# A change to a kernel

A Trainium2 kernel in raw Bass. Each change is traced through the code before it is run; then its result is given, and at the end why.

## The inputs

From the reference program:

~~~python
kernel_name = 'mk_xattn_ffn_d1_seqx_r2_847cc9'
~~~

The reference program's inputs, by name, type and shape:

~~~text
x: float32 [8, 512, 512]
ctx_1024: float32 [8, 512, 512]
mask_BxSxS2_bk1: bool [8, 512, 512]
L0_xattn_W_merge: float32 [512, 512]
L0_xattn_b_merge: float32 [512]
L0_ffn_clip_x: float32 [1]
L0_ffn_clip_down: float32 [1]
L0_ffn_w_gate: float32 [1408, 512]
L0_ffn_w_up: float32 [1408, 512]
L0_ffn_w_down: float32 [512, 1408]
~~~

## The kernel

This version passes the check below. Parts that the changes do not touch are left out, as marked.

~~~python
from contextlib import ExitStack
import concourse.bass as bass
from concourse import mybir
F32 = mybir.dt.float32
F32R = mybir.dt.float32r
F16 = mybir.dt.float16
BF16 = mybir.dt.bfloat16
U8 = mybir.dt.uint8
I8 = mybir.dt.int8
ALU = mybir.AluOpType
ACT = mybir.ActivationFunctionType
AX_X = mybir.AxisListType.X
ALL_MAX = bass.bass_isa.ReduceOp.max
P = 128
LOWEST = -3.0e38
MASKED = -2.0 ** 100
ROUND = 12582912.0
QMAX = 127.0
EPS = 1e-5
def cross_attention_ffn(nc, x, context, mask, w_merge, b_merge, clip_x, clip_down,
                        w_gate, w_up, w_down, out):
    B, L, D = x.shape
    I = w_gate.shape[0]
    T = L // P
    NI = I // P
    SCALE = float(D) ** -0.5
    DA = (NI + 1) // 2
# ... lines 28 to 32 left out
    x1_dram = nc.dram_tensor("x1_dram", (B, P, T * D), F32, kind="Internal").ap()
    h_dram = nc.dram_tensor("h_dram", (B, P, NI * L), F32, kind="Internal").ap()
    d_scale_dram = nc.dram_tensor("d_scale_dram", (T, P), F32, kind="Internal").ap()
    with ExitStack() as whole:
        def keep(name, shape, dt):
            return whole.enter_context(nc.sbuf_tensor(name, shape, dt))
# ... lines 39 to 51 left out
        x_back = whole.enter_context(nc.semaphore("x_back"))
        x_free = [whole.enter_context(nc.semaphore(f"x_free{i}")) for i in range(3)]
        def attention():
            with ExitStack() as ctx:
                def sb(name, shape, dt):
                    return ctx.enter_context(nc.sbuf_tensor(name, shape, dt))
                def pb(name, shape, dt):
                    return ctx.enter_context(nc.psum_tensor(name, shape, dt))
                def sem(name):
                    return ctx.enter_context(nc.semaphore(name))
# ... lines 62 to 74 left out
                WCOLS = max(4 * D, 2 * D + I)
# ... lines 76 to 127 left out
                def loads_of_x(n):
                    return 16 * (n // 3 + (n % 3 != 0))
                def c_loaded(n):
                    return 16 * (n // 2 + n % 2)
                def gu_tiles(n):
                    first = 3 * (n // 2) + 2 * (n % 2)
                    return range(first, min(first + 2 - n % 2, NI)) if n < B - 1 else range(0)
                def down_tile(n):
                    return n // 2 if n % 2 else None
                def gu_columns(n, g, i):
                    tiles = gu_tiles(n)
                    at = (g * len(tiles) + i - tiles[0]) * D
                    return slice(at, at + D)
                def down_columns(n):
                    at = 2 * len(gu_tiles(n)) * D
                    return slice(at, at + I)
                def w_columns(n):
                    return 2 * len(gu_tiles(n)) * D + (I if n % 2 else 0)
                def w_banks(n):
                    gu = [(g, i) for g in range(2) for i in gu_tiles(n)]
                    half = [("d", 0, DA), ("d", DA, NI)] if n % 2 else []
                    if not gu:
                        return [None, None, *half]
                    return [("gu", g, i) for g, i in gu] + half
                def through(n, count):
                    return sum(count(m) for m in range(n + 1))
                def banks_used(n):
                    return sum(b is not None for b in w_banks(n))
                def w_count(n, k):
                    return through(n - 1, banks_used) + sum(b is not None for b in w_banks(n)[:k + 1])
                def parts(n):
                    return (len(gu_tiles(n)) > 0) + n % 2
                def rounds(n):
                    return 2 * len(gu_tiles(n)) + n % 2
                def w_loads(n):
                    return 16 * (2 * (len(gu_tiles(n)) > 0) + n % 2)
# ... lines 164 to 166 left out
                def _(sp):
                    def load_c(n):
                        sp.dma_start(cx[n % 2][:], ctx_t[n]).then_inc(c_in[n % 2], 16)
                    def load_x(n):
                        sp.dma_start(xs[n % 3][:], x_t[n]).then_inc(x_in[n % 3], 16)
                    def load_mask(n):
                        sp.dma_start(mk[:], mask_t[n]).then_inc(mask_in, 16)
                    def load_w(n):
                        tiles = gu_tiles(n)
                        if len(tiles):
                            for g, w in enumerate((w_gate, w_up)):
                                at = gu_columns(n, g, tiles[0]).start
                                sp.dma_start(
                                    wst[:, at:at + len(tiles) * D].rearrange("p (t d) -> p t d", d=D),
                                    w[tiles[0] * P:(tiles[-1] + 1) * P, :].rearrange("(t p) d -> p t d", p=P)).then_inc(w_in, 16)
                        if n % 2:
                            r = down_tile(n)
                            sp.dma_start(wst[:, down_columns(n)], w_down[r * P:(r + 1) * P, :]).then_inc(w_in, 16)
                    def store_x1(n, t):
                        sp.wait_ge(x1_made, T * n + t + 1)
                        sp.dma_start(x1_dram[n].rearrange("p (t d) -> p t d", t=T)[:, t, :],
                                     xs[n % 3][:, t, :]).then_inc(x_free[n % 3], 16)
                    def store_scale(n):
                        r = down_tile(n)
                        sp.wait_ge(w_step, through(n, parts))
                        with nc.allow_non_contiguous_dma(reason="scales of a few rows"):
                            sp.dma_start(d_scale_dram[r].rearrange("(p a) -> p a", a=1),
                                         d_step[:, r:r + 1]).then_inc(scale_stored, 16)
# ... lines 195 to 238 left out
                def _(gp):
                    def make_mneg(n):
                        gp.wait_ge(mask_in, 16 * (n + 1))
                        if n:
                            gp.wait_ge(masked, T * n)
                        nc.gpsimd.tensor_scalar(mneg[:], mk[:], MASKED, None, ALU.mult).then_inc(mneg_made, 1)
                    def make_rstd1(n):
                        if n == 0:
                            for t in range(T):
                                gp.wait_ge(var1, t + 1)
                                nc.gpsimd.tensor_tensor(rstd1[:, t:t + 1], ve1[:, t:t + 1], minus_half[:, t:t + 1],
                                                        ALU.pow).then_inc(rstd1_made, 1)
                        else:
                            gp.wait_ge(var1, T + n)
                            nc.gpsimd.tensor_tensor(rstd1[:], ve1[:], minus_half[:], ALU.pow).then_inc(rstd1_made, 1)
                    def make_rstd2(m):
                        gp.wait_ge(var2, m + 1)
                        nc.gpsimd.tensor_tensor(ln2[:, m, 4 * T:5 * T], ve2[:, m, :], minus_half[:],
                                                ALU.pow).then_inc(rstd2_made, 1)
                    def add_bias(n):
                        if n == 0:
                            gp.wait_ge(const_in, 48)
                        for t in range(T):
                            gp.wait_ge(q_ready, T * n + t + 1)
                            nc.gpsimd.tensor_tensor(xs[n % 3][:, t, :], xs[n % 3][:, t, :], bias[:],
                                                    ALU.add).then_inc(resid_ready, 1)
                    def make_c_lo(n):
                        gp.wait_ge(c_hid, n + 1)
                        nc.gpsimd.tensor_tensor(c_lo[:], cx[n % 2][:], c_hi[:].bitcast(F32), ALU.subtract).then_inc(c_ready, 1)
                    nc.gpsimd.memset(minus_half[:], -0.5).then_inc(consts, 1)
                    nc.gpsimd.memset(ident[:], 0.0).then_inc(consts, 1)
                    gp.wait_ge(consts, 2)
                    nc.gpsimd.affine_select(out=ident[:], in_=ident[:], compare_op=ALU.not_equal, fill=1.0,
                                            base=0, pattern=[[-1, P]], channel_multiplier=1).then_inc(consts, 1)
                    gp.wait_ge(consts, 3)
                    nc.gpsimd.tensor_copy(ident16[:], ident[:]).then_inc(consts, 1)
                    make_rstd1(0)
                    make_mneg(0)
                    for n in range(B):
                        add_bias(n)
                        if n < B - 1:
                            make_rstd1(n + 1)
                            make_mneg(n + 1)
                        make_c_lo(n)
                        if n:
                            make_rstd2(n - 1)
                    make_rstd2(B - 1)
                @block.scalar
                def _(act):
                    def transposed_hi(n, g):
                        act.wait_ge(t_done, 2 * T * n + g + 1)
                        if n and g in (0, T):
                            act.wait_ge(s_done, T * n)
                        dst = cT_hi if g < T else qT_hi
                        r = slice(g % T * P, (g % T + 1) * P)
                        nc.scalar.activation(dst[:, :, r], tr[g % 4][:].rearrange("p (h l) -> p h l", h=T),
                                             ACT.Copy).then_inc(t_hi, 1)
                    def exps(n, t):
                        act.wait_ge(nmaxed, T * n + t + 1)
                        nc.scalar.activation(probs[t % 3][:], probs[t % 3][:], ACT.Exp, bias=nmax[:, t:t + 1],
                                             scale=SCALE, accum_out=rsum[:, t:t + 1]).then_inc(exped, 1)
                    def probs_hi(n, t):
                        act.wait_ge(rinved, T * n + t + 1)
                        if n and t == 0:
                            act.wait_ge(g_done, T * n)
                        nc.scalar.activation(p_hi[:, t, :], probs[t % 3][:], ACT.Copy,
                                             scale=rinv[:, t:t + 1]).then_inc(p_hid, 1)
                    def mixed_hi(n, k):
                        act.wait_ge(g_done, T * n + k + 1)
                        if n and k == 0:
                            act.wait_ge(o_done, T * n)
                        nc.scalar.activation(g_hi[:, k, :], mm[k][:], ACT.Copy).then_inc(g_hid, 1)
                    def merge_hi(k):
                        act.wait_ge(wm_done, k + 1)
                        nc.scalar.activation(wm_hi[:, k, :], tr[k][:], ACT.Copy).then_inc(wm_hid, 1)
                    def norm1(n, t):
                        act.wait_ge(nmr1_made, n + T if n else t + 1)
                        if n and t == 0:
                            act.wait_ge(t_done, 2 * T * n)
                        nc.scalar.activation(qn[:, t, :], xs[n % 3][:, t, :], ACT.Identity, bias=nmr1[:, t:t + 1],
                                             scale=rstd1[:, t:t + 1]).then_inc(q_ready, 1)
                    def context_hi(n):
                        if n:
                            act.wait_ge(c_in[n % 2], c_loaded(n))
                            act.wait_ge(o_done, T * n)
                        else:
                            for t in range(T):
                                act.wait_ge(c0_in[t], 16)
                        nc.scalar.activation(c_hi[:], cx[n % 2][:], ACT.Copy).then_inc(c_hid, 1)
                    def weights_round(n):
                        act.wait_ge(w_inved, through(n, parts))
# ... lines 330 to 340 left out
                    def weights_out(n, k):
# ... lines 342 to 347 left out
                        if kind == "gu":
                            nc.scalar.activation(gu_T[:, a, :, b * P:(b + 1) * P],
                                                 held[:, 0:D].rearrange("p (h r) -> p h r", h=T),
                                                 ACT.Copy).then_inc(w_out, 1)
                        else:
                            r = down_tile(n)
                            nc.scalar.activation(wd_T[:, a:b, r * P:(r + 1) * P],
                                                 held[:, 0:(b - a) * P].rearrange("p (i r) -> p i r", r=P),
                                                 ACT.Copy).then_inc(w_out, 1)
                    act.wait_ge(consts, 4)
                    nc.scalar.activation(expc[:, 0:1], minus_half[:, 0:1], ACT.Exp).then_inc(warmed, 1)
# ... lines 359 to 408 left out
                def _(dve):
                    def transposed_lo(n, g):
                        dve.wait_ge(t_hi, 2 * T * n + g + 1)
                        hi, lo = (cT_hi, cT_lo) if g < T else (qT_hi, qT_lo)
                        r = slice(g % T * P, (g % T + 1) * P)
                        nc.vector.tensor_tensor(lo[:, :, r], tr[g % 4][:].rearrange("p (h l) -> p h l", h=T),
                                                hi[:, :, r].bitcast(F32), ALU.subtract).then_inc(t_lo, 1)
                    def merge_lo(k):
                        dve.wait_ge(wm_hid, k + 1)
                        nc.vector.tensor_tensor(wm_lo[:, k, :], tr[k][:], wm_hi[:, k, :].bitcast(F32),
                                                ALU.subtract).then_inc(wm_ready, 1)
                    def first_norm(t):
                        dve.wait_ge(x0_in[t], 16)
                        nc.vector.bn_stats(st1[:, t, :], xs[0][:, t, :]).then_inc(stat1, 1)
                        dve.wait_ge(stat1, t + 1)
                        nc.vector.bn_aggr(mv1[:, t, :], st1[:, t, :]).then_inc(mean1, 1)
                        dve.wait_ge(mean1, t + 1)
                        nc.vector.tensor_scalar_add(ve1[:, t:t + 1], mv1[:, t, 1:2], EPS).then_inc(var1, 1)
                    def first_bias(t):
                        dve.wait_ge(rstd1_made, t + 1)
                        nc.vector.scalar_tensor_tensor(nmr1[:, t:t + 1], mv1[:, t, 0:1], -1.0, rstd1[:, t:t + 1], ALU.mult,
                                                       ALU.mult).then_inc(nmr1_made, 1)
                    def row_stats1(n, a, b):
                        if a == 0:
                            dve.wait_ge(x_in[n % 3], loads_of_x(n))
                        for t in range(a, b):
                            nc.vector.bn_stats(st1[:, t, :], xs[n % 3][:, t, :]).then_inc(stat1, 1)
                        if b < T:
                            return
                        dve.wait_ge(stat1, T * (n + 1))
                        for t in range(T):
                            nc.vector.bn_aggr(mv1[:, t, :], st1[:, t, :]).then_inc(mean1, 1)
                        dve.wait_ge(mean1, T * (n + 1))
                        nc.vector.tensor_scalar_add(ve1[:], mv1[:, :, 1], EPS).then_inc(var1, 1)
                    def row_bias1(n):
                        dve.wait_ge(rstd1_made, n + T)
                        dve.wait_ge(q_ready, T * n)
                        nc.vector.scalar_tensor_tensor(nmr1[:], mv1[:, :, 0], -1.0, rstd1[:], ALU.mult,
                                                       ALU.mult).then_inc(nmr1_made, 1)
                    def mask_and_max(n, t):
                        dve.wait_ge(s_done, T * n + t + 1)
                        if t == 0:
                            dve.wait_ge(mneg_made, n + 1)
                        if t >= 3:
                            dve.wait_ge(p_ready, T * n + t - 2)
                        nc.vector.tensor_tensor_reduce(
                            out=probs[t % 3][:], in0=mm[t][:], in1=mneg[:, t, :], scale=1.0, scalar=LOWEST,
                            op0=ALU.add, op1=ALU.max, accum_out=rmax[:, t:t + 1]).then_inc(masked, 1)
                        dve.wait_ge(masked, T * n + t + 1)
                        nc.vector.tensor_scalar(nmax[:, t:t + 1], rmax[:, t:t + 1], -SCALE, None,
                                                ALU.mult).then_inc(nmaxed, 1)
                    def invert_sum(n, t):
                        dve.wait_ge(exped, T * n + t + 1)
                        nc.vector.reciprocal(rinv[:, t:t + 1], rsum[:, t:t + 1]).then_inc(rinved, 1)
                    def probs_lo(n, t):
                        dve.wait_ge(p_hid, T * n + t + 1)
                        nc.vector.scalar_tensor_tensor(p_lo[:, t, :], probs[t % 3][:], rinv[:, t:t + 1],
                                                       p_hi[:, t, :].bitcast(F32), ALU.mult,
                                                       ALU.subtract).then_inc(p_ready, 1)
                    def add_residual(m, k):
                        dve.wait_ge(o_done, T * m + k + 1)
                        dve.wait_ge(resid_ready, T * m + k + 1)
                        nc.vector.tensor_tensor_reduce(
                            out=xs[m % 3][:, k, :], in0=mm[k][:], in1=xs[m % 3][:, k, :], scale=1.0, scalar=LOWEST,
                            op0=ALU.add, op1=ALU.max, accum_out=ln2[:, m, 2 * T + k:2 * T + k + 1]).then_inc(x1_made, 1)
                    def row_stats2(m, k):
                        dve.wait_ge(x1_made, T * m + k + 1)
                        nc.vector.bn_stats(st2[:, k, :], xs[m % 3][:, k, :]).then_inc(stat2, 1)
                    def row_min2(m, k):
                        nc.vector.tensor_reduce(ln2[:, m, 3 * T + k:3 * T + k + 1], xs[m % 3][:, k, :], AX_X,
                                                ALU.min).then_inc(min2, 1)
                    def means(m):
                        return ln2[:, m, 0:2 * T].rearrange("p (t two) -> p t two", two=2)
                    def aggregate2(m, k):
                        dve.wait_ge(stat2, T * m + k + 1)
                        nc.vector.bn_aggr(ln2[:, m, 2 * k:2 * k + 2], st2[:, k, :]).then_inc(row2_made, 1)
                    def variances2(m):
                        dve.wait_ge(row2_made, T * (m + 1))
                        nc.vector.tensor_scalar_add(ve2[:, m, :], means(m)[:, :, 1], EPS).then_inc(var2, 1)
                    def mixed_lo(n, k):
                        dve.wait_ge(g_hid, T * n + k + 1)
                        nc.vector.tensor_tensor(g_lo[:, k, :], mm[k][:], g_hi[:, k, :].bitcast(F32),
                                                ALU.subtract).then_inc(g_ready, 1)
# ... lines 492 to 518 left out
                    def weights16(n):
                        dve.wait_ge(w_rounded, through(n, rounds))
                        cols = slice(0, w_columns(n))
                        nc.vector.tensor_copy(wst16[:, cols], w8[:, cols]).then_inc(w16, 1)
                    def clip_factors():
                        dve.wait_ge(clip_exp, 1)
                        nc.vector.tensor_scalar_add(expc[:], expc[:], 1.0).then_inc(clip_add, 1)
                        dve.wait_ge(clip_add, 1)
                        nc.vector.reciprocal(sig127[:], expc[:]).then_inc(clip_rec, 1)
                        dve.wait_ge(clip_rec, 1)
                        nc.vector.tensor_scalar(sig127[:], sig127[:], 1.0 / QMAX, None, ALU.mult).then_inc(clip_made, 1)
# ... lines 530 to 624 left out
                @block.tensor
                def _(pe):
                    def transposes(n, g):
                        if g < T:
                            if n == 0:
                                pe.wait_ge(c0_in[g], 16)
                            else:
                                pe.wait_ge(c_in[n % 2], c_loaded(n))
                                if n == 1:
                                    pe.wait_ge(wm_ready, g + 1)
                                elif w_banks(n - 2)[g] is not None:
                                    pe.wait_ge(w_out, w_count(n - 2, g))
                            src = cx[n % 2]
                        else:
                            pe.wait_ge(q_ready, T * n + g - T + 1)
                            pe.wait_ge(t_lo, 2 * T * n + g - T + 1)
                            src = qn
                        for h in range(T):
                            last = nc.tensor.transpose(tr[g % 4][:, h * P:(h + 1) * P],
                                                       src[:, g % T, h * P:(h + 1) * P], ident[:])
                        last.then_inc(t_done, 1)
                    def product(bank, a_hi, a_lo, b_hi, b_lo, m, done, split=None, before=0):
                        cols = slice(m * P, (m + 1) * P)
                        for t in range(T):
                            if m == 0 and split is not None:
                                pe.wait_ge(split, before + t + 1)
                            nc.tensor.matmul(bank[:], a_hi[:, t, cols], b_hi[:, t, :], start=t == 0, stop=False)
                            nc.tensor.matmul(bank[:], a_hi[:, t, cols], b_lo[:, t, :], start=False, stop=False)
                            last = nc.tensor.matmul(bank[:], a_lo[:, t, cols], b_hi[:, t, :], start=False,
                                                    stop=t == T - 1)
                        last.then_inc(done, 1)
                    def scores(n, k):
                        if n:
                            pe.wait_ge(g_ready, T * (n - 1) + k + 1)
                        pe.wait_ge(t_lo, 2 * T * n + T + k + 1)
                        product(mm[k], qT_hi, qT_lo, cT_hi, cT_lo, k, s_done)
                    def merged(m, k):
                        if k == 0:
                            pe.wait_ge(c_ready, m + 1)
                        if m < B - 1:
                            pe.wait_ge(masked, T * (m + 1) + k + 1)
                        product(mm[k], c_hi, c_lo, g_hi, g_lo, k, o_done, g_ready, T * m)
                    def mixed(n, k):
                        if n:
                            pe.wait_ge(x1_made, T * (n - 1) + k + 1)
                        elif k == 0:
                            pe.wait_ge(wm_ready, T)
                        product(mm[k], p_hi, p_lo, wm_hi, wm_lo, k, g_done, p_ready, T * n)
                    def weights(n, k):
                        bank = w_banks(n)[k]
                        if bank is None:
                            return
                        pe.wait_ge(w16, n + 1)
                        if n < B - 1:
                            pe.wait_ge(t_lo, 2 * T * (n + 1) + T + k + 1)
                        elif w_banks(n - 1)[k] is not None:
                            pe.wait_ge(w_out, w_count(n - 1, k))
                        held = tr[k][:].bitcast(F16)
                        kind, a, b = bank
# ... lines 684 to 687 left out
                        for h in range(blocks):
                            last = nc.tensor.transpose(held[:, h * P:(h + 1) * P],
                                                       wst16[:, at + h * P:at + (h + 1) * P], ident16[:])
                        last.then_inc(w_done, 1)
                    def merge_transpose(k):
                        if k == 0:
                            pe.wait_ge(wm_in, 16)
                        for o in range(T):
                            last = nc.tensor.transpose(tr[k][:, o * P:(o + 1) * P],
                                                       xs[2][:, o, k * P:(k + 1) * P], ident[:])
                        last.then_inc(wm_done, 1)
                    pe.wait_ge(consts, 4)
                    for g in range(T):
                        transposes(0, g)
# ... lines 702 to 730 left out
        def ffn():
            SLOTS = 5
            SPILL = B - SLOTS
            MAXED = ((0, 2, 4), (2, 4, 5), (4, 6, 7), (6, 8, 8), (8, NI - 1, NI - 1), (NI - 1, NI, NI - 1))
            NM = len(MAXED)
            PIECES = ((0, 1), (1, 3), (3, 6), (6, NI))
            NP = len(PIECES)
            with ExitStack() as ctx:
                def sb(name, shape, dt):
                    return ctx.enter_context(nc.sbuf_tensor(name, shape, dt))
                def pb(name, shape, dt):
                    return ctx.enter_context(nc.psum_tensor(name, shape, dt))
                def sem(name):
                    return ctx.enter_context(nc.semaphore(name))
                hid = sb("hid", [P, SLOTS + 1, NI * L], F32)
# ... lines 746 to 751 left out
                SILU_AT = [i % 2 for i in range(NI - 1)] + [(NI - 1) % 2 if NI % 2 == 0 else 2]
# ... lines 753 to 770 left out
                gu = [pb(f"gu{i}", [P, 512], F32) for i in range(6)]
                tp = [pb(f"tp{i}", [P, 512], F32) for i in range(2)]
                yb = [*gu, *tp]
                x_in = [sem("fx_in0"), sem("fx_in1")]
                far_made = sem("far_made")
                top_made, top_turned, top_found, top_spread, top_back = (
                    sem("top_made"), sem("top_turned"), sem("top_found"), sem("top_spread"), sem("top_back"))
                top_all, scaled, inverted, q_set, mul_set = (
                    sem("top_all"), sem("scaled"), sem("inverted"), sem("q_set"), sem("mul_set"))
                own_affine = sem("own_affine")
                affine, ints, turned, xT_out = sem("affine"), sem("ints"), sem("turned"), sem("xT_out")
                gate_done, up_done, silu_done, hidden = (
                    sem("gate_done"), sem("up_done"), sem("silu_done"), sem("hidden"))
                hmaxed, hrun, slot_free, slot_back = sem("hmaxed"), sem("hrun"), sem("slot_free"), [sem(f"slot_back{i}") for i in range(SPILL)]
                h_rounded, h_int, down_done = sem("h_rounded"), sem("h_int"), sem("down_done")
                r_in, stored = [sem(f"r_in{i}") for i in range(4)], [sem(f"stored{i}") for i in range(4)]
                y_scaled, y_added, pool_end = sem("y_scaled"), sem("y_added"), sem("pool_end")
                warmed = sem("f_warmed")
                passed = sem("f_passed")
                block = ctx.enter_context(nc.Block())
                mean = ln2[:, :, 0:2 * T].rearrange("p b (t two) -> p b t two", two=2)[:, :, :, 0]
                rstd = ln2[:, :, 4 * T:5 * T]
                def rows(a):
                    return a[:].rearrange("p (b t) -> p b t", t=T)
                def static(n, k):
                    return isinstance(n, int) and n == k
                def times(n, p, k=16):
                    return k * ((n - p) // 2 + 1) if isinstance(n, int) else (k // 2) * (n + 2 - p)
                def slot2(s):
                    return (s + SPILL - 2) % SLOTS
                batch2 = [B - 2, B - 1, *range(SPILL, B - 2), *range(SPILL)]
                assert all(slot2(s) == batch2[s] % SLOTS for s in range(SLOTS))
                def steps(engine, step, peel):
                    for n in range(peel):
                        step(n, n % 2)
                    with engine.Fori(0, (B - 2 * peel) // 2) as j:
                        step(2 * j + peel, peel % 2)
                        step(2 * j + peel + 1, (peel + 1) % 2)
                    for n in range(B - peel, B):
                        step(n, n % 2)
                @block.sync
                def _(sp):
                    sp.sem_inc(slot_free, 16 * SLOTS)
                    def load(b, p, done):
                        sp.dma_start(xr[p][:], x1_dram[b].rearrange("p (t d) -> p t d", t=T)).then_inc(done[p], 16)
                    sp.wait_ge(x_free[2], 64 * len(range(2, B, 3)))
                    sp.wait_ge(x_free[1], 64 * len(range(1, B, 3)))
                    load(1, 1, x_in)
                    for b in range(SPILL):
                        for n in (2 * b, 2 * b + 1):
                            sp.wait_ge(affine, T * (n + 1))
                            if n == 0:
                                sp.wait_ge(own_affine, T // 2)
                            load(n + 2, n % 2, x_in)
                        sp.wait_ge(hrun, b + 1)
                        sp.dma_start(h_dram[b], hid[:, b, :]).then_inc(slot_free, 16)
                        sp.wait_ge(slot_free, 16 * (SLOTS + b + 1))
                    def load_residual(s):
                        sp.dma_start(ring[s % 4][:], x1_dram[batch2[s]].rearrange("p (t d) -> p t d", t=T)).then_inc(r_in[s % 4], 16)
                    sp.wait_ge(hidden, NI * B)
                    load_residual(2)
                    load_residual(3)
                    for s in range(B):
                        if s < SPILL:
                            sp.wait_ge(h_rounded, NP * (s + 1))
                            sp.dma_start(hid[:, slot2(s), :], h_dram[s]).then_inc(slot_back[s], 16)
                        if 0 < s <= B - 4:
                            sp.wait_ge(stored[(s - 1) % 4], 16 * ((s - 1) // 4 + 1))
                            load_residual(s + 3)
                        if s < B - 1:
                            sp.wait_ge(y_added, T * (s + 1))
                            sp.dma_start(out_t[batch2[s]], ring[s % 4][:]).then_inc(stored[s % 4], 16)
                        else:
                            for t in range(T):
                                sp.wait_ge(y_added, T * s + t + 1)
                                sp.dma_start(out_t[batch2[s]][:, t, :], ring[s % 4][:, t, :]).then_inc(stored[s % 4], 16)
                    for i in range(3):
                        sp.wait_ge(stored[i], 32)
                    sp.wait_ge(stored[3], 16 * (T + 1))
                @block.gpsimd
                def _(gp):
                    gp.wait_ge(hrun, B)
                    nc.gpsimd.partition_all_reduce(top[:], hmax[:, NM:NM + 1], P, ALL_MAX).then_inc(top_all, 1)
                    gp.wait_ge(top_all, 1)
                    nc.gpsimd.tensor_tensor(done0[:], top[:], top[:], ALU.mult).then_inc(pool_end, 1)
                @block.scalar
                def _(act):
                    def layer_norm(b, p):
                        if static(b, 0):
                            act.wait_ge(x_back, 16)
                            act.wait_ge(q_set, 2)
                        else:
                            act.wait_ge(x_in[p], times(b, p) - 16 * (1 - p))
                            act.wait_ge(ints, 2 * b)
                        for t in range(T // 2 if static(b, 0) else T):
                            nc.scalar.activation(y8[:, t, :], xr[p][:, t, :], ACT.Identity,
                                                 bias=q_add[:, bass.ds(T * b + t, 1)],
                                                 scale=q_mul[:, bass.ds(T * b + t, 1)]).then_inc(
                                                     affine, 2 if static(b, 0) else 1)
                    def take_xT(b, p):
                        for g in range(1 if static(b, 0) else 2):
                            act.wait_ge(turned, 2 * b + g + 1)
                            nc.scalar.activation(xT[p][:, 2 * g:2 * g + 2, :].rearrange("p h l -> p (h l)"),
                                                 tp[g][:].bitcast(F16), ACT.Copy).then_inc(xT_out, 1)
                    def take_gate(b, i):
                        act.wait_ge(gate_done, NI * b + i + 1)
                        if not static(b, 0) or i >= 2:
                            act.wait_ge(hidden, NI * b + i - 1)
                        elif static(b, 0):
                            act.wait_ge(mul_set, 1)
                        nc.scalar.activation(silu[SILU_AT[i]], gu[2 * (i % 3)][:], ACT.Silu,
                                             scale=gu_mul[:, 0, i:i + 1]).then_inc(silu_done, 1)
                    nc.scalar.activation(spare[:], clips[:, 0:1], ACT.Silu).then_inc(warmed, 1)
                    layer_norm(0, 0)
                    take_xT(0, 0)
                    def step(b, p):
                        last = static(b, B - 1)
                        for i in range(NI):
                            take_gate(b, i)
                            if i == 0 and not last:
                                layer_norm(b + 1, 1 - p)
                            if i == 8 and not last:
                                take_xT(b + 1, 1 - p)
                    steps(act, step, 1)
                    def round_hidden(s):
                        if s >= SLOTS:
                            act.wait_ge(slot_back[s - SLOTS], 16)
                        for k, (a, b) in enumerate(PIECES):
                            if s:
                                act.wait_ge(h_int, NP * (s - 1) + k + 1)
                            nc.scalar.activation(h8[:, a:b, :].rearrange("p i l -> p (i l)"),
                                                 hid[:, slot2(s), a * L:b * L], ACT.Copy,
                                                 scale=inv[:, 1:2]).then_inc(h_rounded, 1)
                    act.wait_ge(inverted, 2)
                    for s in range(B):
                        round_hidden(s)
                @block.vector
                def _(dve):
                    def scale_of(i, largest):
                        nc.vector.tensor_tensor(scl[:, i:i + 1], largest, sig127[:, i:i + 1],
                                                ALU.mult).then_inc(scaled, 1)
                        dve.wait_ge(scaled, i + 1)
                        nc.vector.reciprocal(inv[:, i:i + 1], scl[:, i:i + 1]).then_inc(inverted, 1)
# ... lines 914 to 917 left out
                    dve.wait_ge(top_turned, 1)
                    nc.vector.tensor_reduce(top_one[:], tp[0][0:1, 0:P], AX_X, ALU.max).then_inc(top_found, 1)
                    dve.wait_ge(top_found, 1)
                    nc.vector.tensor_copy(top_row[:], top_one[:].to_broadcast([1, P])).then_inc(top_spread, 1)
                    dve.wait_ge(top_back, 1)
                    scale_of(0, tp[1][:, 0:1])
                    dve.wait_ge(inverted, 1)
                    nc.vector.tensor_scalar(rows(q_mul), rstd, inv[:, 0:1], None, ALU.mult).then_inc(q_set, 1)
                    dve.wait_ge(q_set, 1)
                    nc.vector.scalar_tensor_tensor(rows(q_add), mean, -1.0, rows(q_mul), ALU.mult,
                                                   ALU.mult).then_inc(q_set, 1)
                    dve.wait_ge(q_set, 2)
                    def quantise(b, k):
                        half = 1 - k if static(b, 0) else k
                        part = slice(half * T // 2, (half + 1) * T // 2)
                        if static(b, 0) and half == 1:
                            dve.wait_ge(own_affine, T // 2)
                        else:
                            dve.wait_ge(affine, T if static(b, 0) else T * b + (half + 1) * T // 2)
                        if not static(b, 0):
                            dve.wait_ge(turned, 2 * b)
                        nc.vector.tensor_copy(xi[:, part, :], y8[:, part, :]).then_inc(ints, 1)
                    def make_hidden(b, i):
                        dve.wait_ge(silu_done, NI * b + i + 1)
                        dve.wait_ge(up_done, NI * b + i + 1)
                        if i == 0:
                            dve.wait_ge(slot_free, 16 * b + 16)
                        nc.vector.scalar_tensor_tensor(hid[:, b % SLOTS, i * L:(i + 1) * L], gu[2 * (i % 3) + 1][:],
                                                       gu_mul[:, 1, i:i + 1], silu[SILU_AT[i]], ALU.mult,
                                                       ALU.mult).then_inc(hidden, 1)
                    def largest_hidden(b, k):
                        lo, hi, _ = MAXED[k]
                        dve.wait_ge(hidden, NI * b + hi)
                        dve.sem_inc(passed, 1)
                        nc.vector.tensor_reduce(hmax[:, k:k + 1], hid[:, b % SLOTS, lo * L:hi * L], AX_X,
                                                ALU.max, apply_absolute_value=True).then_inc(hmaxed, 1)
                    dve.wait_ge(x_back, 16)
                    for t in range(T // 2, T):
                        nc.vector.tensor_scalar(y8[:, t, :], xr[0][:, t, :], q_mul[:, t:t + 1], q_add[:, t:t + 1],
                                                ALU.mult, ALU.add).then_inc(own_affine, 1)
                    quantise(0, 0)
                    quantise(0, 1)
                    nc.vector.tensor_scalar(gu_mul[:], gu_scale[:], scl[:, 0:1], None, ALU.mult).then_inc(mul_set, 1)
                    dve.wait_ge(turned, 2)
                    nc.vector.tensor_copy(xT[0][:, 2:4, :].rearrange("p h l -> p (h l)"),
                                          tp[1][:].bitcast(F16)).then_inc(xT_out, 1)
                    def step(b, p):
                        last = static(b, B - 1)
                        for i in range(NI):
                            make_hidden(b, i)
                            if i in (2, 3) and not last:
                                quantise(b + 1, i - 2)
                            for k, (_, _, after) in enumerate(MAXED):
                                if i == after:
                                    largest_hidden(b, k)
                        dve.wait_ge(hmaxed, NM * (b + 1))
                        nc.vector.tensor_reduce(hmax[:, NM:NM + 1], hmax[:], AX_X, ALU.max).then_inc(hrun, 1)
                    steps(dve, step, 1)
                    dve.wait_ge(top_all, 1)
                    scale_of(1, top[:])
                    nc.vector.tensor_scalar(d_mul[:], d_scale[:], scl[:, 1:2], None, ALU.mult).then_inc(mul_set, 1)
                    def widen_hidden(s):
                        for k, (a, b) in enumerate(PIECES):
                            dve.wait_ge(h_rounded, NP * s + k + 1)
                            if k == 0 and s >= 2:
                                dve.wait_ge(down_done, T * (s - 1))
                            nc.vector.tensor_copy(hq[s % 2][:, a:b, :], h8[:, a:b, :]).then_inc(h_int, 1)
                    def scale(s, t):
                        dve.wait_ge(down_done, T * s + t + 1)
                        if s == 0:
                            dve.wait_ge(mul_set, 2)
                        if t == T - 1:
                            dve.wait_ge(y_added, T * s + 1)
                        elif t == 0 and s:
                            dve.wait_ge(y_added, T * s)
                        nc.vector.tensor_tensor(yd[:, t % 3, :], yb[T * (s % 2) + t][:], d_mul[:], ALU.mult).then_inc(y_scaled, 1)
                    def add(s, t):
                        dve.wait_ge(y_scaled, T * s + t + 1)
                        if t == 0 and s >= 2:
                            dve.wait_ge(r_in[s % 4], 16 * (s // 4 + (s % 4 >= 2)))
                        r = ring[s % 4][:, t, :]
                        nc.vector.tensor_tensor(r, yd[:, t % 3, :], r, ALU.add).then_inc(y_added, 1)
                    def finish(s):
                        for t in range(T):
                            scale(s, t)
                            if t:
                                add(s, t - 1)
                        add(s, T - 1)
                    for s in range(B):
                        widen_hidden(s)
                        if s:
                            finish(s - 1)
                    finish(B - 1)
                @block.tensor
                def _(pe):
                    def turn(b, p):
                        for g in range(2):
                            if not static(b, 0):
                                pe.wait_ge(xT_out, 2 * (b - 1) + g + 1)
                            bank = tp[g][:].bitcast(F16)
                            for k in range(T):
                                if g == 0 and k % (T // 2) == 0:
                                    pe.wait_ge(ints, 2 * b + k // (T // 2) + 1)
                                t = (k + T // 2) % T if static(b, 0) else k
                                for h in range(2):
                                    last = nc.tensor.transpose(bank[:, h * L + t * P:h * L + (t + 1) * P],
                                                               xi[:, t, (2 * g + h) * P:(2 * g + h + 1) * P],
                                                               ident16[:])
                            last.then_inc(turned, 1)
                    def gate_up(b, p, i):
                        if i == 0:
                            pe.wait_ge(xT_out, 2 * (b + 1))
                        before = i - 3 if i >= 3 else max(k for k in range(NI) if k % 3 == i) - NI
                        if before >= 0 or not static(b, 0):
                            pe.wait_ge(hidden, NI * b + before + 1)
                        for g, done in enumerate((gate_done, up_done)):
                            for h in range(T):
                                last = nc.tensor.matmul(gu[2 * (i % 3) + g][:], gu_T[:, g, h, i * P:(i + 1) * P],
                                                        xT[p][:, h, :], start=h == 0, stop=h == T - 1)
                            last.then_inc(done, 1)
                    pe.wait_ge(top_made, 1)
                    nc.tensor.transpose(tp[0][0:1, 0:P], tops[:], ident[:]).then_inc(top_turned, 1)
                    pe.wait_ge(top_spread, 1)
                    nc.tensor.transpose(tp[1][:, 0:1], top_row[:], ident[0:1, 0:1]).then_inc(top_back, 1)
                    turn(0, 0)
                    def step(b, p):
                        for i in range(NI):
                            gate_up(b, p, i)
                            if i == 6 and not static(b, B - 1):
                                turn(b + 1, 1 - p)
                    steps(pe, step, 1)
                    def down(s):
                        order = [(i, t) for t in range(T) for i in range(NI)]
                        if s == 0:
                            order.sort()
                        begin = {a: k for k, (a, b) in enumerate(PIECES)}
                        waited = set()
                        for i, t in order:
                            if i in begin and i not in waited:
                                waited.add(i)
                                pe.wait_ge(h_int, NP * s + begin[i] + 1)
                            if i == 0:
                                if s < 2:
                                    pe.wait_ge(hidden, NI * B)
                                else:
                                    pe.wait_ge(y_scaled, T * (s - 2) + t + 1)
                            last = nc.tensor.matmul(yb[T * (s % 2) + t][:], hq[s % 2][:, i, t * P:(t + 1) * P],
                                                    wd_T[:, i, :], start=i == 0, stop=i == NI - 1)
                            if i == NI - 1:
                                last.then_inc(down_done, 1)
                    for s in range(B):
                        down(s)
        attention()
        ffn()
_INS = ['x', 'ctx_1024', 'mask_BxSxS2_bk1', 'L0_xattn_W_merge', 'L0_xattn_b_merge', 'L0_ffn_clip_x',
        'L0_ffn_clip_down', 'L0_ffn_w_gate', 'L0_ffn_w_up', 'L0_ffn_w_down']
_OUTS = [((8, 512, 512), 'float32')]
def kernel(**inputs):
# ... lines 1076 to 1081 left out
    for name in _INS:
        a = _np.ascontiguousarray(inputs[name])
        arrays[f"in_{name}_dram"] = a
        args.append(nc.dram_tensor(f"in_{name}_dram", a.shape, _mybir.dt.from_np(a.dtype), kind="ExternalInput").ap())
    for i, (shape, dtype) in enumerate(_OUTS):
        dt = _mybir.dt.from_np(_np.dtype(dtype))
        args.append(nc.dram_tensor(f"out_{i}_dram", shape, dt, kind="ExternalOutput").ap())
# ... lines 1089 to 1093 left out
~~~

## The check

Each version is built for the chip and then run in the instruction-level simulator with its race detector on. The run must end, and the outputs must be finite and agree with the reference within bounds. A version can fail by a data race, a semaphore race, a deadlock, NaN or inf, wrong values, a read of memory that it has not written, or a refusal by the build. The simulator fills memory that was never written with NaN and refuses most reads of bytes that still belong to an earlier tile.

## Change 1, to the kernel above

~~~diff
--- before.py
+++ after.py
@@ -779,6 +779,7 @@
                     sem("top_all"), sem("scaled"), sem("inverted"), sem("q_set"), sem("mul_set"))
                 own_affine = sem("own_affine")
                 affine, ints, turned, xT_out = sem("affine"), sem("ints"), sem("turned"), sem("xT_out")
+                xT_in = [sem("xT_in0"), sem("xT_in1")]
                 gate_done, up_done, silu_done, hidden = (
                     sem("gate_done"), sem("up_done"), sem("silu_done"), sem("hidden"))
                 hmaxed, hrun, slot_free, slot_back = sem("hmaxed"), sem("hrun"), sem("slot_free"), [sem(f"slot_back{i}") for i in range(SPILL)]
@@ -816,15 +817,21 @@
                     sp.wait_ge(x_free[2], 64 * len(range(2, B, 3)))
                     sp.wait_ge(x_free[1], 64 * len(range(1, B, 3)))
                     load(1, 1, x_in)
-                    for b in range(SPILL):
-                        for n in (2 * b, 2 * b + 1):
-                            sp.wait_ge(affine, T * (n + 1))
-                            if n == 0:
-                                sp.wait_ge(own_affine, T // 2)
+                    sp.wait_ge(affine, T)
+                    sp.wait_ge(own_affine, T // 2)
+                    load(2, 0, x_in)
+                    for n in range(1, B):
+                        sp.wait_ge(affine, T * (n + 1))
+                        if n + 2 < B:
                             load(n + 2, n % 2, x_in)
-                        sp.wait_ge(hrun, b + 1)
-                        sp.dma_start(h_dram[b], hid[:, b, :]).then_inc(slot_free, 16)
-                        sp.wait_ge(slot_free, 16 * (SLOTS + b + 1))
+                        sp.wait_ge(ints, 2 * (n + 1))
+                        for t in range(T):
+                            sp.dma_start_transpose(xT[n % 2][:, :, t * P:(t + 1) * P], xi[:, t, :]).then_inc(xT_in[n % 2], 16)
+                        if n <= SPILL:
+                            sp.wait_ge(hrun, n)
+                            if n > 1:
+                                sp.wait_ge(slot_free, 16 * (SLOTS + n - 1))
+                            sp.dma_start(h_dram[n - 1], hid[:, n - 1, :]).then_inc(slot_free, 16)
                     def load_residual(s):
                         sp.dma_start(ring[s % 4][:], x1_dram[batch2[s]].rearrange("p (t d) -> p t d", t=T)).then_inc(r_in[s % 4], 16)
                     sp.wait_ge(hidden, NI * B)
@@ -868,10 +875,9 @@
                                                  scale=q_mul[:, bass.ds(T * b + t, 1)]).then_inc(
                                                      affine, 2 if static(b, 0) else 1)
                     def take_xT(b, p):
-                        for g in range(1 if static(b, 0) else 2):
-                            act.wait_ge(turned, 2 * b + g + 1)
-                            nc.scalar.activation(xT[p][:, 2 * g:2 * g + 2, :].rearrange("p h l -> p (h l)"),
-                                                 tp[g][:].bitcast(F16), ACT.Copy).then_inc(xT_out, 1)
+                        act.wait_ge(turned, 1)
+                        nc.scalar.activation(xT[p][:, 0:2, :].rearrange("p h l -> p (h l)"),
+                                             tp[0][:].bitcast(F16), ACT.Copy).then_inc(xT_out, 1)
                     def take_gate(b, i):
                         act.wait_ge(gate_done, NI * b + i + 1)
                         if not static(b, 0) or i >= 2:
@@ -889,8 +895,6 @@
                             take_gate(b, i)
                             if i == 0 and not last:
                                 layer_norm(b + 1, 1 - p)
-                            if i == 8 and not last:
-                                take_xT(b + 1, 1 - p)
                     steps(act, step, 1)
                     def round_hidden(s):
                         if s >= SLOTS:
@@ -927,15 +931,17 @@
                     nc.vector.scalar_tensor_tensor(rows(q_add), mean, -1.0, rows(q_mul), ALU.mult,
                                                    ALU.mult).then_inc(q_set, 1)
                     dve.wait_ge(q_set, 2)
-                    def quantise(b, k):
+                    def quantise(b, k, p=1):
                         half = 1 - k if static(b, 0) else k
                         part = slice(half * T // 2, (half + 1) * T // 2)
                         if static(b, 0) and half == 1:
                             dve.wait_ge(own_affine, T // 2)
                         else:
                             dve.wait_ge(affine, T if static(b, 0) else T * b + (half + 1) * T // 2)
-                        if not static(b, 0):
-                            dve.wait_ge(turned, 2 * b)
+                        if static(b, 1):
+                            dve.wait_ge(turned, 2)
+                        elif not static(b, 0):
+                            dve.wait_ge(xT_in[1 - p], times(b, 2 - p, 64) - 64 * p)
                         nc.vector.tensor_copy(xi[:, part, :], y8[:, part, :]).then_inc(ints, 1)
                     def make_hidden(b, i):
                         dve.wait_ge(silu_done, NI * b + i + 1)
@@ -966,7 +972,7 @@
                         for i in range(NI):
                             make_hidden(b, i)
                             if i in (2, 3) and not last:
-                                quantise(b + 1, i - 2)
+                                quantise(b + 1, i - 2, 1 - p)
                             for k, (_, _, after) in enumerate(MAXED):
                                 if i == after:
                                     largest_hidden(b, k)
@@ -1012,8 +1018,6 @@
                 def _(pe):
                     def turn(b, p):
                         for g in range(2):
-                            if not static(b, 0):
-                                pe.wait_ge(xT_out, 2 * (b - 1) + g + 1)
                             bank = tp[g][:].bitcast(F16)
                             for k in range(T):
                                 if g == 0 and k % (T // 2) == 0:
@@ -1026,7 +1030,10 @@
                             last.then_inc(turned, 1)
                     def gate_up(b, p, i):
                         if i == 0:
-                            pe.wait_ge(xT_out, 2 * (b + 1))
+                            if static(b, 0):
+                                pe.wait_ge(xT_out, 2)
+                            else:
+                                pe.wait_ge(xT_in[p], times(b, p, 64) - 64 * (1 - p))
                         before = i - 3 if i >= 3 else max(k for k in range(NI) if k % 3 == i) - NI
                         if before >= 0 or not static(b, 0):
                             pe.wait_ge(hidden, NI * b + before + 1)
@@ -1043,8 +1050,6 @@
                     def step(b, p):
                         for i in range(NI):
                             gate_up(b, p, i)
-                            if i == 6 and not static(b, B - 1):
-                                turn(b + 1, 1 - p)
                     steps(pe, step, 1)
                     def down(s):
                         order = [(i, t) for t in range(T) for i in range(NI)]
~~~

### Trace

1. The hunks, in order.
- `xT_in`: two new semaphores.
- SP: the load/spill loop is rewritten. It issues four `dma_start_transpose` per batch 1..7 from `xi` into `xT[n % 2]`, and moves the `slot_free` wait.
- ACT `take_xT`: only batch 0, `tp[0]` into `xT[0][:, 0:2]`.
- ACT step: the call at `i == 8` is removed.
- DVE `quantise`: new parameter `p`; the `xi` reuse wait moves from `turned` to `xT_in[1 - p]` for b >= 2.
- DVE step passes `1 - p`.
- PE `turn`: the `xT_out` wait is removed.
- PE `gate_up`: waits on `xT_in[p]` when b > 0.
- PE step: the call of `turn` at `i == 6` is removed.

2. Constants: the output shape gives B=8, L=D=512, so T=4, SLOTS=5 and SPILL=3. `steps(..., 1)` runs b=0 statically, then `Fori` with j=0,1,2 for b=1..6, then b=7 statically.

3. Batch 0. PE `turn(0, 0)` raises `turned` to 2. ACT waits for 1 and raises `xT_out`. DVE does `dve.wait_ge(turned, 2)` and raises it again. PE waits for `xT_out` 2, exactly the two increments that exist. `quantise(1, k, 1)` receives the integer 1, so `static(b, 1)` holds and it waits `turned` 2: PE has finished reading `xi`. Nothing later asks for more of `turned` or `xT_out`.

4. PE counts, `times(b, p, 64) - 64 * (1 - p)`. In the loop `times` is `32 * (b + 2 - p)`. b=1, p=1 gives 64; b=2, p=0 gives 128-64=64; b=3 gives 128; b=6 gives 256-64=192. Static b=7 gives 64*4=256. Semaphore 1 receives batches 1,3,5,7 at 4*16=64 each; semaphore 0 receives 2,4,6. Each wait equals the full total through its own batch.

5. DVE counts, `times(b, 2 - p, 64) - 64 * p` on `xT_in[1 - p]`. b=2, p=0: 32*2=64 on semaphore 1, batch 1 complete. b=3, p=1: 32*4-64=64 on semaphore 0, batch 2 complete. b=6: 192 on semaphore 1, batches 1,3,5. b=7: 256-64=192 on semaphore 0, batches 2,4,6. So `xi` is rewritten only after the preceding transposes have fully landed.

6. Four DMAs in flight share one semaphore: can a partial mixture satisfy a wait? The Trainium skill's DMA page warns that only full counts mean landed data. Every wait is for all four. The next four increments on that semaphore come at n+2, after SP waits `ints, 2 * (n + 3)`. That follows `quantise(n+2)`, which comes after DVE's wait for batch n. The PE side is covered too: `affine` for n+2 follows `take_gate(n+1, 0)`, reached by PE after its wait for batch n. No other increment can fill either count.

7. Can a transpose overwrite `xT[n % 2]` while PE reads batch n-2? SP first waits `affine, T * (n + 1)`. `layer_norm(n)` is traced after `take_gate(n-1, 0)`, which waits `gate_done, NI * (n-1) + 1`. That matmul follows all of batch n-2 on PE, and the skill's TensorE page states that matmuls complete in program order. For n=2 this also covers the ACT and DVE writes of `xT[0]`, since PE waited for `xT_out` 2. For n=1, `xT[1]` has had no earlier user.

8. RAW on `xi`: SP waits `ints, 2 * (n + 1)`. Batch 0 gives 2, batch 1 gives 4, batch 7 gives 16. Both halves are complete before any transpose, which reads all 512 columns of `xi[:, t, :]`. `y8` reuse is still held by `act.wait_ge(ints, 2 * b)`.

9. Loads of `xr`: `load(1,1)`, `load(2,0)`, then n=1..5 load 3..7, the same set as before. `load(2, 0)` follows `affine` 4 (two increments of 2) and `own_affine` 2, covering both readers of `xr[0]`. `load(3,1)` follows `affine` 8.

10. Cycle test, first trip. SP n=1: `affine` 8 needs `load(1)` and gate 0 of batch 0; `ints` 4 needs DVE at i=2,3 of batch 0. Neither needs a transpose. Transposes of batch 1 are issued, and only then does SP wait `hrun` 1, the end of DVE batch 0. PE may start batch 1 meanwhile. n=2: `affine` 12 needs gate 0 of batch 1, fed by transposes already issued; `ints` 6 needs batch 1's own at 64; transposes, then `hrun` 2. Middle trip n=3: `load(3)` was issued at n=1, and `ints` 8 needs batch 2's transposes, issued before `hrun` 2. At n=7, `affine` 32 and `ints` 16 arise in batch 6, and its transposes precede SP's wait for `hidden, NI * B`. Every producer precedes its waiter.

11. Spills. The initial value is 80. The n=1 spill gives 96; n=2 waits for 96 before its spill to 112; n=3 waits for 112 before its spill to 128. DVE waits 96, 112, 128 at b=5,6,7, so increments of two spills never mix. The removed final SP wait for 128 might have protected the read of `h_dram[2]`. SP waits `hidden, NI * B` first, and `make_hidden(7, 0)` waits `slot_free` 128, so the write has landed by then.

12. Removed work and PSUM: `tp[0]` and `tp[1]` return as `yb[6]`, `yb[7]` in `down(1)`. Their last readers raised `xT_out`, for which PE waited before batch 0. `gu` bank reuse still rests on `hidden`. If lines 746 to 770 alias `xT` or `xi` with later buffers, the batch-7 transposes are still finished before `hidden` reaches NI*B, through the wait for 256 on PE.

13. Legality and layout of the transpose. PE transposed `xi` into a bank bitcast to F16 with `ident16`, so `xi` is a 2-byte tensor. The destination is SBUF, the issuer is SP, which is HWDGE, and 128 partitions is a multiple of 16. Each destination slice starts at t*256 bytes within a row, a multiple of 32 if `xT` itself starts so. All transposes come from one stream, so the two-stream corruption the DMA page warns of does not arise. There is no cast or accumulate. The needed result is `xT[p, h, t*P + l] = xi[l, t, h*P + p]`: 512 transposed rows folded as (h p) into [128, 4, 128]. That is the block order `turn` produced, column block 2g+h at index 2g+h. The Trainium skill does not say how the builder folds a three-dimensional destination, so this rests on the natural block order.

14. Weighing. The counts agree on first, middle and last trips, buffer reuse is ordered both ways, and no cycle appears. The riskiest new access is the DMA write of `xT[n % 2]` against PE's reads for batch n-2; it is closed by `sp.wait_ge(affine, T * (n + 1))` through `gate_done`. What remains open is the builder's acceptance and folding of the SBUF-to-SBUF transpose with a three-dimensional output; refusal or wrong values would be the failure there. The forecast is a pass.

Verdict before the run: it passes the check (chance of passing: 77 in 100).

### Result

The version passed the check. It also gave the right result on a Trainium2 chip.

## Why change 1 passed

A near version deadlocked:

~~~text
DeadlockException: Deadlock detected!
simulate(): machine quiescent with 27 timeline(s) still parked — deadlock:
  core 0 I-3882: parked on SemWait { wait: SyncWait { sync_type: semaphore, id: 185, ant_name: Some("ints"), wait_mode: sem_ge_imm, wait_value: Some(6), wait_reg: None }, receive_overhead_ns: 0 }
  core 0 I-3971: parked on SemWait { wait: SyncWait { sync_type: semaphore, id: 195, ant_name: Some("hrun"), wait_mode: sem_ge_imm, wait_value: Some(8), wait_reg: None }, receive_overhead_ns: 35 }
[cut]
~~~

From that version to this one:

~~~diff
--- before.py
+++ after.py
@@ -942,5 +942,5 @@
                             dve.wait_ge(turned, 2)
                         elif not static(b, 0):
-                            dve.wait_ge(xT_in[1 - p], times(b, 1 + p, 64) - 64 * p)
+                            dve.wait_ge(xT_in[1 - p], times(b, 2 - p, 64) - 64 * p)
                         nc.vector.tensor_copy(xi[:, part, :], y8[:, part, :]).then_inc(ints, 1)
                     def make_hidden(b, i):
~~~

The easiest place to break is the reuse of `xi`: DVE may overwrite it only after the previous batch's four transposes have landed. The line is `dve.wait_ge(xT_in[1 - p], times(b, 2 - p, 64) - 64 * p)`.

SP adds 4 * 16 = 64 per batch, odd batches on `xT_in[1]`, even ones on `xT_in[0]`. In the loop `times` gives 32 * (b + 2 - its second argument). For b=2, p=0 the wait is 32 * 2 = 64, exactly batch 1. For b=3, p=1 it is 128 - 64 = 64, exactly batch 2. For b=7 it is 192: batches 2, 4 and 6.

The near version's `1 + p` gives 32 * 3 = 96 for b=2. `xT_in[1]` stands at 64, and batch 3 cannot add more until SP gets past batch 2. DVE stops inside `quantise(2, 0)`, before its copy, so `ints` stays at 4. The message shows `ints` awaited at 6, which is SP's `sp.wait_ge(ints, 2 * (n + 1))` at n=2. `hrun` awaited at 8 is Pool's `gp.wait_ge(hrun, B)`. DVE's own parked line is not in the printed part, but this wait is the only line that differs between the two versions. By the same count, b=3 would have waited for only 32 of 64, too early (not run).

The rule comes from the code's counts; the DMA page adds that only the full count means landed data.

The trace in hindsight. The forecast was right. Step 5 decided it: it recounted the `xi` reuse wait as 64, 64, 192 and 192, the very line in which the near version differs. Steps 4, 6 and 10 support it with the PE counts, the shared semaphore and the order of the first trips. Step 13 left the folding of the three-dimensional transpose destination to "the natural block order", a guess; the simulator pass settles it for the builder and simulator, and the stated correct chip result settles it for the chip. Step 12 spoke of possible aliases in left-out lines only conditionally.

To carry over. When PE transposes are replaced by DMA transposes counted on two alternating semaphores, work out each reuse wait for the first even and first odd loop batch, and compare it with the exact total the earlier batches add to that semaphore.
